# DLRM tower: embedding lookup, pairwise dots and a three-layer MLP

A Trainium2 kernel in raw Bass, and a series of changes to it. Each change is traced through the code, then its result is given.

The kernel runs the batch in rounds of 256 rows, with all five engine queues in one block ordered by explicit semaphores. GpSimd gathers rows of the tables outside `SPREAD` by indirect DMA. The seven `SPREAD` tables are fetched on TensorE instead: `spread_ids` broadcasts ids into PSUM, VectorE's `compare` turns them into `onehot`, `fetch` multiplies that with `t_hi` and `t_lo`, and ScalarE copies `fetch_ps` into `vecs`. TensorE then forms the pairwise dots per row, ScalarE and VectorE assemble `inter` and its `x_hi`/`x_lo` split, and three MLP layers follow, overlapped with the next round. Per item m, `ids_spread`, `compared`, `onehot_used` and `fetched` count the steps, with two `onehot` buffers and two halves per item.

## The kernel

This version passes the check below.

~~~python
from contextlib import ExitStack
import concourse.bass as bass
from concourse import mybir
P = 128
ALU = mybir.AluOpType
ACT = mybir.ActivationFunctionType
F32 = mybir.dt.float32
I32 = mybir.dt.int32
F16 = mybir.dt.float16
U32 = mybir.dt.uint32
F32R = mybir.dt.float32r
VECTORS = 27
SPREAD = (5, 6, 9, 14, 18, 24, 26)
ORDER = [f for f in range(VECTORS) if f not in SPREAD] + list(SPREAD)
def dlrm_tower(nc, dense, ids, tables, w1, w1_laid, b1, w2, b2, w3, out):
    B, D = dense.shape
    F = len(tables)
    N = F + 1
    H1, H2 = w1.shape[1], w2.shape[1]
    M1, M2 = H1 // P, H2 // P
    L2 = M1 * M2
    PAIRS = N * (N - 1) // 2
    R = 2 * P
    ROUNDS = B // R
    assert D == P and B % (2 * R) == 0 and w1.shape[0] == 2 * D + PAIRS and N == VECTORS
    PASSES = ROUNDS // 2
    Q = 4
    QS = P // Q
    COLS = 15
    JG = -(-COLS // Q)
    count = [min(JG, COLS - g * JG) for g in range(Q)]
    SECOND = 14
    merged = [(max(1, g * JG), min(12, g * JG + JG - 1) - max(1, g * JG) + 1) for g in range(Q)]
    HALF = QS // 2
    NA, ND = Q * Q + 1, Q * Q
    NR = N - len(SPREAD)
    groups = [list(range(a, min(a + 4, NR))) for a in range(0, NR, 4)]
    NG = len(groups)
    X = len(SPREAD)
    V = tables[SPREAD[0] - 1].shape[0]
    KT = 8
    KP = V // KT
    assert V == KP * KT and KP <= P and all(tables[f - 1].shape[0] == V for f in SPREAD)
    KH = KT // 2
    EARLY = 5
    IN_TILE, BEFORE_DOTS, AFTER_LAYER1, IN_TILE_2, AFTER_LAYER2, AFTER_LAYER3, LAST = [[k] for k in range(7)]
    ITEM_AFTER = (2, 1)
    assert X == 7
    L1 = M1 // 2 * 3 * (JG + 1)
    with ExitStack() as ctx:
        def sb(name, shape, dt=F32):
            return ctx.enter_context(nc.sbuf_tensor(name, shape, dt))
        def ps(name, shape):
            return ctx.enter_context(nc.psum_tensor(name, shape, F32))
        def sem(name):
            return ctx.enter_context(nc.semaphore(name))
        ident = sb("ident", [P, P])
        ones = sb("ones", [P, P])
        idx = [sb(f"idx{v}", [P, F], I32) for v in range(4)]
        rows = [sb(f"rows{u}", [P, NR, D]) for u in range(2)]
        vecs = [sb(f"vecs{s}", [P, 2, P, N]) for s in range(2)]
        inter = sb("inter", [P, JG + 1, P])
        x_hi = sb("x_hi", [P, JG + 1, R], F32R)
        x_lo = sb("x_lo", [P, JG + 1, R], F32R)
        w_hi = sb("w_hi", [P, JG + 1, H1], F32R)
        w_lo = sb("w_lo", [P, JG + 1, H1], F32R)
        w2_sb = sb("w2_sb", [P, M1, H2])
        w3_sb = sb("w3_sb", [P, M2])
        b1_sb = sb("b1_sb", [P, M1])
        b2_sb = sb("b2_sb", [P, M2])
        h1_sb = sb("h1_sb", [P, M1, R])
        h2_sb = sb("h2_sb", [P, M2, R])
        y_sb = sb("y_sb", [P, B // P])
        y_rows = sb("y_rows", [B // P, P])
        ids_all = h1_sb[:, 0:2, :].rearrange("p m r -> p (m r)")[:, 0:B // P * F].bitcast(I32).rearrange(
            "p (t f) -> p t f", f=F)
        w_dense2 = sb("w_dense2", [P, H1])
        ids_f = w_dense2[:, 0:B // P * X].rearrange("p (t k) -> p t k", k=X)
        ids_t = sb("ids_t", [X, B], F16)
        pick_f = vecs[0][:].rearrange("p t b n -> p (t b n)")[0:X, 0:X * P].rearrange(
            "p (k q) -> p k q", q=P)
        pick = sb("pick", [X, X, P], F16)
        row_of_i = sb("row_of_i", [P, KT], I32)
        row_of = sb("row_of", [P, KT])
        t_hi = sb("t_hi", [P, X, KT, D], F32R)
        t_lo = sb("t_lo", [P, X, KT, D], F32R)
        mask_i = sb("mask_i", [P, JG], I32)
        mask_f = sb("mask_f", [P, JG])
        mask = sb("mask", [P, JG], I32)
        SIZE = KT * D
        WP = SIZE // H1
        W_PIECES = -(-(JG + 1) // WP)
        N_PIECES = X + W_PIECES
        IN_VECS = min(X, 2 * P * N // SIZE)
        assert SIZE % H1 == 0 and X <= IN_VECS + 1 and W_PIECES == 3 and (JG + 1) % WP == 1
        def places(n):
            return slice((n - X) * WP, min((n - X + 1) * WP, JG + 1))
        def piece(n, hi):
            if n < X:
                return (t_hi if hi else t_lo)[0:KP, n].rearrange("p t d -> p (t d)")
            return (w_hi if hi else w_lo)[:, places(n), :].rearrange("p j n -> p (j n)")
        def staged_piece(n):
            if n < IN_VECS:
                return vecs[1][:].rearrange("p t b n -> p (t b n)")[0:KP, n * SIZE:(n + 1) * SIZE]
            if n < X:
                return w2_sb[:].rearrange("p m n -> p (m n)")[0:KP]
            if n < N_PIECES - 1:
                return h1_sb[:].rearrange("p m r -> p (m r)")
            return h2_sb[:].rearrange("p m r -> p (m r)")
        onehot = [[sb(f"onehot{b}_{h}", [P, KH, R], F32R) for h in range(2)] for b in range(2)]
        vec_ps = [ps(f"vec_ps{k}", [P, 512]) for k in range(2)]
        dots_ps = ps("dots_ps", [P, 2, 512])
        h1_ps = ps("h1_ps", [P, M1 // 2, R])
        h2_ps = ps("h2_ps", [P, M2, R])
        ids_ps = ps("ids_ps", [P, 512])
        fetch_ps = ps("fetch_ps", [P, 512])
        ones_set = sem("ones_set")
        ident_made = sem("ident_made")
        picks_zero = sem("picks_zero")
        picks_made = sem("picks_made")
        picks_cast = sem("picks_cast")
        rows_counted = sem("rows_counted")
        rows_cast = sem("rows_cast")
        mask_begun = sem("mask_begun")
        mask_steps = sem("mask_steps")
        ids_in = sem("ids_in")
        ids_cast = sem("ids_cast")
        ids_turned = sem("ids_turned")
        ids_ready = sem("ids_ready")
        staged = [sem(f"staged{n}") for n in range(N_PIECES)]
        hi_made = sem("hi_made")
        lo_made = sem("lo_made")
        pads_zero = sem("pads_zero")
        dense_w_in = sem("dense_w_in")
        mlp_w_in = sem("mlp_w_in")
        dense_w_sum = sem("dense_w_sum")
        x_hi_made = sem("x_hi_made")
        x_lo_made = sem("x_lo_made")
        idx_in = [sem(f"idx_in{v}") for v in range(4)]
        dense_in = [sem(f"dense_in{u}") for u in range(2)]
        gathered = [[sem(f"gathered{u}_{k}") for k in range(NG)] for u in range(2)]
        tiles_begun = sem("tiles_begun")
        transposed = sem("transposed")
        vecs_by_act = sem("vecs_by_act")
        vecs_by_dve = sem("vecs_by_dve")
        ids_spread = sem("ids_spread")
        compared = sem("compared")
        onehot_used = sem("onehot_used")
        fetched = sem("fetched")
        dots_done = sem("dots_done")
        inter_by_act = sem("inter_by_act")
        inter_by_dve = sem("inter_by_dve")
        quadrants_begun = sem("quadrants_begun")
        h1_done = sem("h1_done")
        relu1_done = sem("relu1_done")
        h2_done = sem("h2_done")
        relu2_done = sem("relu2_done")
        y_done = sem("y_done")
        y_kept = sem("y_kept")
        y_turned = sem("y_turned")
        y_ready = sem("y_ready")
        out_written = sem("out_written")
        def groups_of(tiles):
            return (tiles + 2) * NG
        def item(i, r, k):
            return i * (2 * X) + (r + 1) * X + k, ((r + 1) * X + k) % 2
        def passes(eng, step, last_step):
            step((0, 0), None)
            with eng.Fori(0, PASSES - 1) as i:
                step((i, 1), (i, 0))
                step((i + 1, 0), (i, 1))
            last_step(PASSES - 1)
        def first_half(i, r):
            return 1 if isinstance(i, int) and i == PASSES - 1 and r == 1 else 0
        def h1_half(half, spare):
            return fetch_ps[:].rearrange("p (m r) -> p m r", r=R) if spare and half else h1_ps
        def ids_at(m):
            if not isinstance(m, int) or m >= 2 * X:
                return ids_ps[:, 0:R]
            bank = (ids_ps[:], h1_ps[:].rearrange("p m r -> p (m r)"), h2_ps[:].rearrange("p m r -> p (m r)"),
                    dots_ps[:, 0, :] if m < X else ids_ps[:])[m % X // 2]
            return bank[:, m % X % 2 * R:(m % X % 2 + 1) * R]
        block = ctx.enter_context(nc.Block())
        @block.sync
        def _(sp):
            def load_idx(i, v):
                sp.dma_start(idx[v][:], ids[bass.ds(i * (4 * P) + v * P, P), :]).then_inc(idx_in[v], 16)
            def load_dense(i, v):
                u = v % 2
                sp.dma_start(rows[u][:, 0, :], dense[bass.ds(i * (4 * P) + v * P, P), :]).then_inc(dense_in[u], 16)
            load_idx(0, 0)
            sp.dma_start(ids_all, ids.rearrange("(t p) f -> p t f", p=P)).then_inc(ids_in, 16)
            for v in range(1, 4):
                load_idx(0, v)
            for v in range(2):
                load_dense(0, v)
            for n in range(N_PIECES):
                if n == X:
                    sp.wait_ge(ids_cast, X)
                    sp.wait_ge(ids_turned, 4)
                    sp.dma_start(w_dense2[:], w1[D + PAIRS:2 * D + PAIRS, :]).then_inc(dense_w_in, 16)
                if n == X + 1:
                    sp.wait_ge(hi_made, n)
                    sp.wait_ge(lo_made, n)
                if n < X:
                    src = tables[SPREAD[n] - 1].rearrange("(p t) d -> p (t d)", t=KT)
                else:
                    src = w1_laid[:, places(n).start * H1:places(n).stop * H1]
                sp.dma_start(staged_piece(n), src).then_inc(staged[n], 16)
                if n == X - 1:
                    with nc.allow_non_contiguous_dma(reason="a few hundred numbers, once"):
                        sp.dma_start(b1_sb[:], b1.rearrange("(m p) -> p m", p=P)).then_inc(mlp_w_in, 16)
                        sp.dma_start(b2_sb[:], b2.rearrange("(m p) -> p m", p=P)).then_inc(mlp_w_in, 16)
                        sp.dma_start(w3_sb[:], w3.rearrange("(m p) o -> p (m o)", p=P)).then_inc(mlp_w_in, 16)
                if n == X:
                    sp.wait_ge(hi_made, X)
                    sp.wait_ge(lo_made, X)
                    sp.dma_start(w2_sb[:], w2.rearrange("(m p) n -> p m n", p=P)).then_inc(mlp_w_in, 16)
            def refill(i, v, more):
                sp.wait_ge(transposed, i * (4 * NG) + groups_of(v + 1))
                load_dense(*((i, v + 2) if v < 2 else (i + 1, v - 2)))
                if more:
                    load_idx(i + 1, v)
            with sp.Fori(0, PASSES - 1) as i:
                for v in range(4):
                    refill(i, v, True)
            for v in range(2):
                refill(PASSES - 1, v, False)
            sp.wait_ge(y_ready, 1)
            sp.dma_start(out.rearrange("(t p) o -> t (p o)", p=P), y_rows[:]).then_inc(out_written, 16)
            sp.wait_ge(out_written, 16)
        @block.gpsimd
        def _(pool):
            def gather_tile(v):
                for k, group in enumerate(groups):
                    for s in group:
                        f = ORDER[s]
                        if f:
                            nc.gpsimd.indirect_dma_start(
                                out=rows[v % 2][:, s, :], out_offset=None, in_=tables[f - 1][:, :],
                                in_offset=bass.IndirectOffsetOnAxis(ap=idx[v][:, f - 1:f].bitcast(U32), axis=0),
                            ).then_inc(gathered[v % 2][k], 16)
            pool.iota(row_of_i[:], pattern=[[1, KT]], base=0, channel_multiplier=KT).then_inc(rows_counted, 1)
            pool.iota(mask_i[:], pattern=[[-1, JG]], base=0, channel_multiplier=1).then_inc(mask_begun, 1)
            pool.memset(ones[:], 1.0).then_inc(ones_set, 1)
            pool.memset(pick_f, 0.0).then_inc(picks_zero, 1)
            pool.wait_ge(ones_set, 1)
            pool.affine_select(out=ident[:], in_=ones[:], compare_op=ALU.is_equal, fill=0.0, base=0,
                               pattern=[[-1, P]], channel_multiplier=1).then_inc(ident_made, 1)
            pool.wait_ge(picks_zero, 1)
            pool.affine_select(out=pick_f, in_=pick_f, compare_op=ALU.not_equal, fill=1.0, base=0,
                               pattern=[[-1, X], [0, P]], channel_multiplier=1).then_inc(picks_made, 1)
            with pool.Fori(0, PASSES) as i:
                for v in range(4):
                    pool.wait_ge(idx_in[v], i * 16 + 16)
                    pool.wait_ge(transposed, i * (4 * NG) + groups_of(v - 1))
                    pool.sem_inc(tiles_begun, 1)
                    gather_tile(v)
        @block.tensor
        def _(pe):
            def transpose_rows(i, v, ks=range(NG), after=lambda k: None):
                u = v % 2
                for k in ks:
                    group = groups[k]
                    kk = v * NG + k
                    n_gathers = len([f for f in group if f])
                    pe.wait_ge(gathered[u][k], i * (32 * n_gathers) + (v // 2 + 1) * 16 * n_gathers)
                    if k == 0:
                        pe.wait_ge(dense_in[u], i * 32 + (v // 2 + 1) * 16)
                    freed = vecs_by_dve if kk % 2 else vecs_by_act
                    pe.wait_ge(freed, i * (2 * NG) + kk // 2 + 1)
                    for n, s in enumerate(group):
                        last = pe.transpose(vec_ps[kk % 2][:, n * P:(n + 1) * P], rows[u][:, s, :],
                                            ident[:])
                    last.then_inc(transposed, 1)
                    after(k)
            def dots(i, v):
                end = (v + 1) * NG
                vs = vecs[v // 2][:, v % 2]
                pe.wait_ge(vecs_by_act, i * (2 * NG) + (end + 1) // 2 + 1)
                pe.wait_ge(vecs_by_dve, i * (2 * NG) + end // 2 + 1)
                if v % 2 == 0:
                    pe.wait_ge(fetched, i * (2 * X) + (v // 2 + 1) * X)
                if not (isinstance(i, int) and i == 0 and v == 0):
                    pe.wait_ge(inter_by_act, i * (4 * NA) + v * NA)
                    pe.wait_ge(inter_by_dve, i * (4 * ND) + v * ND)
                for b in range(P):
                    q, n = b // QS, b % QS
                    o = (n % HALF) * N
                    last = pe.matmul(dots_ps[q * 32:q * 32 + N, n // HALF, o:o + N], vs[:, b, :],
                                     vs[:, b, :], start=True, stop=True)
                    if n == QS - 1:
                        last.then_inc(dots_done, 1)
            def spread_ids(round_, k, m=None):
                pe.matmul(ids_at(m), pick[:, k, :], ids_t[:, bass.ds(round_ * R, R)],
                          start=True, stop=True).then_inc(ids_spread, 1)
            def fetch(k, m, buf, for_round, halves=(0, 1)):
                for h in halves:
                    pe.wait_ge(compared, m * 2 + h + 1)
                    if h == 0 and not (isinstance(m, int) and m == 0):
                        pe.wait_ge(fetched, m)
                    first_rounds = isinstance(m, int) and m < 2 * X
                    spreads = h == 0 and k < X - 1 and not first_rounds
                    if spreads:
                        pe.wait_ge(compared, m * 2 + 2)
                    for t in range(KH):
                        for part in (t_hi, t_lo):
                            last = pe.matmul(fetch_ps[:, 0:R], part[0:KP, k, h * KH + t, :], onehot[buf][h][0:KP, t, :],
                                             start=(h == 0 and t == 0 and part is t_hi),
                                             stop=(h == 1 and t == KH - 1 and part is t_lo))
                            if spreads and t == 0 and part is t_hi:
                                spread_ids(for_round, k + 1)
                    last.then_inc(onehot_used, 1)
                    if h == 0 and first_rounds and m == X + 1:
                        pe.wait_ge(compared, m * 2 + 2)
                        for n in range(6, X):
                            spread_ids(1, n, X + n)
            def fetch_items(i, r, ks, halves=(0, 1)):
                for k in ks:
                    fetch(k, *item(i, r, k), i * 2 + r + 1, halves)
            def layer1(i, r, half, some=range(L1)):
                spare = isinstance(i, int) and i == PASSES - 1
                tiles = i * 4 + (r + 1) * 2
                bank = h1_half(half, spare)
                for n in some:
                    m, at = divmod(n, 3 * (JG + 1))
                    c0 = (half * (M1 // 2) + m) * P
                    if n == 0 and half == first_half(i, r):
                        pe.wait_ge(lo_made, N_PIECES)
                        pe.wait_ge(mlp_w_in, 64)
                        pe.wait_ge(x_hi_made, tiles)
                    if n == 2 * (JG + 1) and half == first_half(i, r):
                        pe.wait_ge(x_lo_made, tiles)
                    if n == 0 and half == 0:
                        pe.wait_ge(y_kept, i * 2 + r + 1)
                    elif n == 0 and spare:
                        pe.wait_ge(fetched, ROUNDS * X)
                    elif n == 0:
                        pe.wait_ge(relu1_done, i * (2 * M1) + r * M1 + M1 // 2)
                    if at < 2 * (JG + 1):
                        jj, w, x = at // 2, (w_hi, w_lo)[at % 2], x_hi
                    else:
                        jj, w, x = at - 2 * (JG + 1), w_hi, x_lo
                    last = pe.matmul(bank[:, m, :], w[:, jj, c0:c0 + P], x[:, jj, :],
                                     start=(at == 0), stop=(at == 3 * (JG + 1) - 1))
                    if n == L1 - 1:
                        last.then_inc(h1_done, 1)
            def layer2(i, r, some):
                for n in some:
                    m, k = n // M1, (n + first_half(i, r) * (M1 // 2)) % M1
                    if n == 0:
                        pe.wait_ge(relu1_done, i * (2 * M1) + r * M1 + M1 // 2)
                    if n == M1 // 2:
                        pe.wait_ge(relu1_done, i * (2 * M1) + (r + 1) * M1)
                    last = pe.matmul(h2_ps[:, m, :], w2_sb[:, k, m * P:(m + 1) * P],
                                     h1_sb[:, k, :], start=(n % M1 == 0), stop=(n % M1 == M1 - 1))
                    if n == L2 - 1:
                        last.then_inc(h2_done, 1)
            def layer3(i, r):
                pe.wait_ge(relu2_done, i * (2 * M2) + (r + 1) * M2)
                for t in range(R // P):
                    for k in range(M2):
                        last = pe.matmul(h1_ps[:, 0, t:t + 1], h2_sb[:, k, t * P:(t + 1) * P], w3_sb[:, k:k + 1],
                                         start=(k == 0), stop=(k == M2 - 1))
                last.then_inc(y_done, 1)
            pe.sem_inc(transposed, groups_of(0))
            pe.wait_ge(ident_made, 1)
            pe.wait_ge(ids_cast, X)
            for n, bank in enumerate((vec_ps[0], vec_ps[1], ids_ps, fetch_ps)):
                for t in range(4):
                    last = pe.transpose(bank[0:X, t * P:(t + 1) * P], ids_f[:, 4 * n + t, :], ident[:])
                last.then_inc(ids_turned, 1)
            pe.wait_ge(ids_ready, 4)
            pe.wait_ge(picks_cast, 1)
            def fetch_first(items_):
                for k in items_:
                    pe.wait_ge(hi_made, k + 1)
                    pe.wait_ge(lo_made, k + 1)
                    fetch(k, k, k % 2, 0)
            def shares(k, n):
                return range((k - 1) * n // (NG - 1), k * n // (NG - 1)) if k else range(0)
            def step(now, prev):
                i, r = now
                v = r * 2
                if prev:
                    spread_ids(i * 2 + r + 1, 0)
                    def with_layer1(k):
                        layer1(*prev, 0, shares(k, L1))
                        if k == ITEM_AFTER[0]:
                            fetch_items(i, r, IN_TILE)
                    def with_layer2(k):
                        layer2(*prev, shares(k, L2))
                        if k == ITEM_AFTER[1]:
                            fetch_items(i, r, IN_TILE_2)
                    transpose_rows(i, v, after=with_layer1)
                    fetch_items(i, r, BEFORE_DOTS)
                    dots(i, v)
                    layer1(*prev, 1)
                    fetch_items(i, r, AFTER_LAYER1)
                    transpose_rows(i, v + 1, after=with_layer2)
                    fetch_items(i, r, AFTER_LAYER2)
                    layer3(*prev)
                    fetch_items(i, r, AFTER_LAYER3)
                else:
                    for k in range(X):
                        spread_ids(0, k, k)
                    fetch_first(range(EARLY))
                    transpose_rows(i, v)
                    fetch_first(range(EARLY, X - 1))
                    for k in range(6):
                        spread_ids(1, k, X + k)
                    fetch_first([X - 1])
                    dots(i, v)
                    fetch_items(i, r, [0, 1])
                    transpose_rows(i, v + 1)
                    fetch_items(i, r, range(2, X - 2))
                dots(i, v + 1)
                fetch_items(i, r, LAST if prev else [X - 2, X - 1])
            def last_step(i):
                transpose_rows(i, 2, after=lambda k: layer1(i, 0, 0, shares(k, L1)))
                dots(i, 2)
                transpose_rows(i, 3, after=lambda k: layer1(i, 0, 1, shares(k, L1)))
                dots(i, 3)
                layer2(i, 0, range(L2))
                layer1(i, 1, 1)
                layer3(i, 0)
                layer1(i, 1, 0)
                layer2(i, 1, range(L2))
                layer3(i, 1)
            passes(pe, step, last_step)
            pe.wait_ge(y_kept, ROUNDS + 1)
            pe.transpose(h2_ps[0:B // P, 0, 0:P], y_sb[:], ident[:]).then_inc(y_turned, 1)
        def copy_vecs(eng, copy, i, v, k, done):
            kk = v * NG + k
            a, n = groups[k][0], len(groups[k])
            eng.wait_ge(transposed, i * (4 * NG) + groups_of(0) + kk + 1)
            copy(vecs[v // 2][:, v % 2, :, a:a + n].rearrange("p b f -> p f b"),
                 vec_ps[kk % 2][:, 0:n * P].rearrange("p (f b) -> p f b", f=n)).then_inc(done, 1)
        def products_of(q, a, n):
            return dots_ps[q * 32:q * 32 + N, :, 0:HALF * N].rearrange(
                "p h (s j) -> p j h s", j=N)[:, a:a + n]
        def inter_of(q, g, a, n):
            return inter[g * 32:g * 32 + N, a:a + n, q * QS:(q + 1) * QS].rearrange("p j (h s) -> p j h s", h=2)
        @block.scalar
        def _(act):
            def copy_fetched(slot, k, m):
                act.wait_ge(onehot_used, m * 2 + 2)
                nc.scalar.copy(vecs[slot][:, :, :, NR + k],
                               fetch_ps[:, 0:R].rearrange("p (t b) -> p t b", t=2)).then_inc(fetched, 1)
            def copy_items(i, r, ks):
                for k in ks:
                    copy_fetched((r + 1) % 2, k, item(i, r, k)[0])
            act.sem_inc(vecs_by_act, 1)
            def split(n):
                act.wait_ge(staged[n], 16)
                if n == N_PIECES - 1:
                    act.wait_ge(dense_w_sum, 1)
                nc.scalar.copy(piece(n, True), staged_piece(n)).then_inc(hi_made, 1)
            for n in range(X):
                split(n)
                if n >= 2:
                    copy_fetched(0, n - 2, n - 2)
            assert X - 2 == EARLY
            def take_vectors(i, v, ks=range(NG)):
                for k in ks:
                    if (v * NG + k) % 2 == 0:
                        copy_vecs(act, nc.scalar.copy, i, v, k, vecs_by_act)
            def take_products(i, v):
                if not (isinstance(i, int) and i == 0 and v == 0):
                    act.wait_ge(x_lo_made, i * 4 + v)
                for q in range(Q):
                    act.wait_ge(dots_done, i * (4 * Q) + v * Q + q + 1)
                    for g in range(Q):
                        nc.scalar.copy(inter_of(q, g, 0, count[g]),
                                       products_of(q, g * JG, count[g])).then_inc(inter_by_act, 1)
                nc.scalar.copy(inter[:, JG, :], vecs[v // 2][:, v % 2, :, 0]).then_inc(inter_by_act, 1)
            def split_input(i, v):
                act.wait_ge(inter_by_act, i * (4 * NA) + (v + 1) * NA)
                act.wait_ge(inter_by_dve, i * (4 * ND) + (v + 1) * ND)
                nc.scalar.copy(x_hi[:, :, (v % 2) * P:(v % 2 + 1) * P], inter[:]).then_inc(x_hi_made, 1)
            def rectify(i, r, what):
                if what < 2:
                    act.wait_ge(mlp_w_in, 64)
                    act.wait_ge(h1_done, i * 4 + r * 2 + what + 1)
                    what = abs(what - first_half(i, r))
                    bank = h1_half(what, isinstance(i, int) and i == PASSES - 1)
                    for m in range(M1 // 2):
                        k = what * (M1 // 2) + m
                        nc.scalar.activation(h1_sb[:, k, :], bank[:, m, :], ACT.Relu,
                                             bias=b1_sb[:, k:k + 1]).then_inc(relu1_done, 1)
                else:
                    act.wait_ge(h2_done, i * 2 + r + 1)
                    for m in range(M2):
                        nc.scalar.activation(h2_sb[:, m, :], h2_ps[:, m, :], ACT.Relu,
                                             bias=b2_sb[:, m:m + 1]).then_inc(relu2_done, 1)
            def step(now, prev):
                i, r = now
                v = r * 2
                if prev:
                    take_vectors(i, v, range(ITEM_AFTER[0] + 1))
                    copy_items(i, r, IN_TILE)
                    take_vectors(i, v, range(ITEM_AFTER[0] + 1, NG))
                    rectify(*prev, 0)
                    copy_items(i, r, BEFORE_DOTS)
                else:
                    take_vectors(i, v)
                    for k in range(EARLY, X):
                        copy_fetched(0, k, k)
                    split(X)
                    act.wait_ge(lo_made, X)
                take_products(i, v)
                if prev:
                    rectify(*prev, 1)
                split_input(i, v)
                if prev:
                    copy_items(i, r, AFTER_LAYER1)
                    take_vectors(i, v + 1, range(ITEM_AFTER[1] + 1))
                    copy_items(i, r, IN_TILE_2)
                    take_vectors(i, v + 1, range(ITEM_AFTER[1] + 1, NG))
                    rectify(*prev, 2)
                else:
                    copy_items(i, r, [0, 1])
                    take_vectors(i, v + 1)
                    for n in range(X + 1, N_PIECES):
                        split(n)
                copy_items(i, r, AFTER_LAYER2 + AFTER_LAYER3 if prev else range(2, X - 2))
                take_products(i, v + 1)
                split_input(i, v + 1)
                copy_items(i, r, LAST if prev else [X - 2, X - 1])
            def last_step(i):
                take_vectors(i, 2)
                rectify(i, 0, 0)
                take_products(i, 2)
                take_vectors(i, 3)
                rectify(i, 0, 1)
                split_input(i, 2)
                take_products(i, 3)
                split_input(i, 3)
                rectify(i, 0, 2)
                for what in range(3):
                    rectify(i, 1, what)
            passes(act, step, last_step)
        @block.vector
        def _(dve):
            def compare(m, buf, halves=(0, 1)):
                for h in halves:
                    if h == 0:
                        dve.wait_ge(ids_spread, m // X * X + min(X, (m % X // 2 + 1) * 2)
                                    if isinstance(m, int) and m < 2 * X else m + 1)
                    if not (isinstance(m, int) and m < 2):
                        dve.wait_ge(onehot_used, m * 2 - 3 + h)
                    dve.tensor_tensor(
                        onehot[buf][h][0:KP],
                        ids_at(m)[0:KP].rearrange("p (o r) -> p o r", o=1).to_broadcast([KP, KH, R]),
                        row_of[0:KP, h * KH:(h + 1) * KH].rearrange("p (t o) -> p t o", o=1).to_broadcast([KP, KH, R]),
                        ALU.is_equal).then_inc(compared, 1)
            def compare_items(i, r, ks):
                for k in ks:
                    compare(*item(i, r, k))
            dve.sem_inc(vecs_by_dve, 1)
            dve.sem_inc(y_kept, 1)
            dve.wait_ge(ids_in, 16)
            for k, f in enumerate(SPREAD):
                dve.tensor_copy(ids_f[:, :, k], ids_all[:, :, f - 1]).then_inc(ids_cast, 1)
            dve.wait_ge(rows_counted, 1)
            dve.tensor_copy(row_of[:], row_of_i[:]).then_inc(rows_cast, 1)
            dve.wait_ge(picks_made, 1)
            dve.tensor_copy(pick[:], pick_f).then_inc(picks_cast, 1)
            for n, bank in enumerate((vec_ps[0], vec_ps[1], ids_ps, fetch_ps)):
                dve.wait_ge(ids_turned, n + 1)
                dve.tensor_copy(ids_t[:, n * 512:(n + 1) * 512], bank[0:X, :]).then_inc(ids_ready, 1)
            dve.wait_ge(rows_cast, 1)
            def split(n):
                dve.wait_ge(hi_made, n + 1)
                dve.tensor_tensor(piece(n, False), staged_piece(n), piece(n, True).bitcast(F32),
                                  ALU.subtract).then_inc(lo_made, 1)
            def make_mask():
                dve.wait_ge(mask_begun, 1)
                dve.tensor_copy(mask_f[:], mask_i[:]).then_inc(mask_steps, 1)
                dve.wait_ge(mask_steps, 1)
                for g in range(Q):
                    mine = slice(g * 32, (g + 1) * 32)
                    dve.tensor_scalar(mask_f[mine], mask_f[mine], -float(g * (32 + JG) + SECOND // 2), None,
                                      ALU.add).then_inc(mask_steps, 1)
                dve.wait_ge(mask_steps, Q + 1)
                dve.tensor_tensor(mask_f[:], mask_f[:], mask_f[:], ALU.mult).then_inc(mask_steps, 1)
                dve.wait_ge(mask_steps, Q + 2)
                dve.tensor_scalar(mask[:], mask_f[:], 40.0, None, ALU.is_gt).then_inc(mask_steps, 1)
                dve.wait_ge(mask_steps, Q + 3)
                dve.memset(inter[:], 0.0).then_inc(pads_zero, 1)
            for k in range(X):
                split(k)
                if k < EARLY:
                    compare(k, k % 2)
                if k == 1:
                    make_mask()
            def split_weights(pieces):
                for n in pieces:
                    if n == N_PIECES - 1:
                        dve.wait_ge(dense_w_in, 16)
                        dve.wait_ge(staged[n], 16)
                        dense_part = staged_piece(n)
                        dve.tensor_tensor(dense_part, dense_part, w_dense2[:], ALU.add).then_inc(dense_w_sum, 1)
                    split(n)
            def take_vectors(i, v, ks=range(NG)):
                for k in ks:
                    if (v * NG + k) % 2 == 1:
                        copy_vecs(dve, dve.tensor_copy, i, v, k, vecs_by_dve)
            def merge_products(i, v):
                for q in range(Q):
                    dve.wait_ge(inter_by_act, i * (4 * NA) + v * NA + (q + 1) * Q)
                    dve.sem_inc(quadrants_begun, 1)
                    for g, (c, n) in enumerate(merged):
                        a = c - g * JG
                        dve.copy_predicated(
                            inter_of(q, g, a, n),
                            mask[g * 32:g * 32 + N, a:a + n].rearrange("p (j h s) -> p j h s", h=1, s=1).to_broadcast(
                                [N, n, 2, HALF]),
                            products_of(q, c + SECOND, n)).then_inc(inter_by_dve, 1)
            def split_input(i, v):
                dve.wait_ge(x_hi_made, i * 4 + v + 1)
                mine = slice((v % 2) * P, (v % 2 + 1) * P)
                dve.tensor_tensor(x_lo[:, :, mine], inter[:], x_hi[:, :, mine].bitcast(F32),
                                  ALU.subtract).then_inc(x_lo_made, 1)
            def keep_y(i, r):
                dve.wait_ge(y_done, i * 2 + r + 1)
                dve.tensor_copy(y_sb[:, bass.ds(i * 4 + r * 2, 2)], h1_ps[:, 0, 0:2]).then_inc(y_kept, 1)
            def step(now, prev):
                i, r = now
                v = r * 2
                if prev:
                    compare(*item(i, r, 0), [0])
                    take_vectors(i, v, range(0, 2))
                    compare(*item(i, r, 0), [1])
                    compare_items(i, r, [1])
                    take_vectors(i, v, range(2, NG))
                    compare_items(i, r, [2])
                    merge_products(i, v)
                    compare_items(i, r, [3])
                    take_vectors(i, v + 1, range(0, 2))
                    compare_items(i, r, [4])
                    take_vectors(i, v + 1, range(2, NG))
                    compare_items(i, r, [5])
                    split_input(i, v)
                    keep_y(*prev)
                    compare_items(i, r, [6])
                else:
                    take_vectors(i, v)
                    for m in range(EARLY, X + 1):
                        compare(m, m % 2)
                    split_weights([X])
                    merge_products(i, v)
                    split_input(i, v)
                    compare_items(i, r, [1, 2])
                    take_vectors(i, v + 1)
                    compare_items(i, r, [3, 4])
                    split_weights(range(X + 1, N_PIECES))
                    compare_items(i, r, range(5, X - 1))
                merge_products(i, v + 1)
                split_input(i, v + 1)
                if not prev:
                    compare_items(i, r, [X - 1])
            def last_step(i):
                take_vectors(i, 2)
                merge_products(i, 2)
                take_vectors(i, 3)
                split_input(i, 2)
                merge_products(i, 3)
                split_input(i, 3)
                keep_y(i, 0)
                keep_y(i, 1)
            passes(dve, step, last_step)
            dve.wait_ge(y_turned, 1)
            dve.tensor_copy(y_rows[:], h2_ps[0:B // P, 0, 0:P]).then_inc(y_ready, 1)
TABLES = [f"tbl_{f}" for f in range(26)]
INPUTS = ["r_dense_features", "ids", *TABLES, "W_top1", "b_top1", "W_top2", "b_top2", "W_top3"]
def columns_of_pairs():
    pairs = {}
    for c in range(15):
        for i in range(VECTORS):
            if 0 < (i - c) % VECTORS <= 13:
                pairs[i, c] = c
            elif 1 <= c <= 12 and i != c + 14:
                pairs[i, c] = c + 14
    assert len({frozenset(p) for p in ((i, j) for (i, _), j in pairs.items())}) == len(pairs) == 351
    return pairs
def lay_out_w1(w1):
    import numpy as np
    n, d, quadrants = VECTORS, 128, 4
    laid = np.zeros((128, 5, w1.shape[1]), w1.dtype)
    for (i, c), j in columns_of_pairs().items():
        g, jj = divmod(c, 4)
        a, b = sorted((ORDER[i], ORDER[j]))
        laid[32 * g + i, jj] = w1[d + a * n - a * (a + 1) // 2 + b - a - 1]
    laid[:, 4] = w1[:d]
    return laid.reshape(128, -1)
def kernel(**inputs):
    import numpy as np
    import concourse.bacc as bacc
    from concourse.bass_utils import run_bass_kernel_spmd
    nc = bacc.Bacc("TRN2", target_bir_lowering=False, num_devices=1)
    given = {name: np.ascontiguousarray(inputs[name]) for name in INPUTS}
    given["W_top1_laid"] = lay_out_w1(given["W_top1"])
    arrays, aps = {}, {}
    for name, a in given.items():
        arrays[f"in_{name}"] = a
        aps[name] = nc.dram_tensor(f"in_{name}", a.shape, mybir.dt.from_np(a.dtype), kind="ExternalInput").ap()
    batch = aps["r_dense_features"].shape[0]
    out = nc.dram_tensor("out", (batch, 1), F32, kind="ExternalOutput").ap()
    dlrm_tower(nc, aps["r_dense_features"], aps["ids"], [aps[t] for t in TABLES], aps["W_top1"],
               aps["W_top1_laid"], aps["b_top1"], aps["W_top2"], aps["b_top2"], aps["W_top3"], out)
    r = run_bass_kernel_spmd(nc, [arrays], core_ids=[0])
    return r.results[0]["out"]
~~~

## The check

Each version is built for the chip and then run in the instruction-level simulator with its race detector on. The run must end, and the outputs must be finite and agree with the reference within bounds. A version can fail by a data race (a PSUM bank conflict among them), a semaphore race, a deadlock, NaN or inf, wrong values, a read of memory that it has not written, or a refusal by the build. The simulator fills memory that was never written with NaN and refuses most reads of bytes that still belong to an earlier tile.

## Change 1, to the kernel above

~~~diff
--- before.py
+++ after.py
@@ -44,6 +44,8 @@
     KH = KT // 2
     EARLY = 5
     IN_TILE, BEFORE_DOTS, AFTER_LAYER1, IN_TILE_2, AFTER_LAYER2, AFTER_LAYER3, LAST = [[k] for k in range(7)]
+    BY_ACT = (1, 3)
+    BANKS = [(0, 0), (1, 0), (0, 1), (1, 1), (2, 0), (2, 1), (3, 0), (3, 1)][:X]
     ITEM_AFTER = (2, 1)
     assert X == 7
     L1 = M1 // 2 * 3 * (JG + 1)
@@ -84,6 +86,7 @@
         row_of = sb("row_of", [P, KT])
         t_hi = sb("t_hi", [P, X, KT, D], F32R)
         t_lo = sb("t_lo", [P, X, KT, D], F32R)
+        minus_row = sb("minus_row", [P, KT])
         mask_i = sb("mask_i", [P, JG], I32)
         mask_f = sb("mask_f", [P, JG])
         mask = sb("mask", [P, JG], I32)
@@ -145,6 +148,9 @@
         vecs_by_dve = sem("vecs_by_dve")
         ids_spread = sem("ids_spread")
         compared = sem("compared")
+        places_seen = sem("places_seen")
+        compared_by_act = sem("compared_by_act")
+        rows_negated = sem("rows_negated")
         onehot_used = sem("onehot_used")
         fetched = sem("fetched")
         dots_done = sem("dots_done")
@@ -177,9 +183,14 @@
         def ids_at(m):
             if not isinstance(m, int) or m >= 2 * X:
                 return ids_ps[:, 0:R]
+            bank, place = BANKS[m % X]
             bank = (ids_ps[:], h1_ps[:].rearrange("p m r -> p (m r)"), h2_ps[:].rearrange("p m r -> p (m r)"),
-                    dots_ps[:, 0, :] if m < X else ids_ps[:])[m % X // 2]
-            return bank[:, m % X % 2 * R:(m % X % 2 + 1) * R]
+                    dots_ps[:, 0, :] if m < X else ids_ps[:])[bank]
+            return bank[:, place * R:(place + 1) * R]
+        def spreads_before(m):
+            if not isinstance(m, int) or m >= 2 * X:
+                return m + 1
+            return m // X * X + max(n for n in range(X) if BANKS[n][0] == BANKS[m % X][0]) + 1
         block = ctx.enter_context(nc.Block())
         @block.sync
         def _(sp):
@@ -297,6 +308,8 @@
             def fetch(k, m, buf, for_round, halves=(0, 1)):
                 for h in halves:
                     pe.wait_ge(compared, m * 2 + h + 1)
+                    if isinstance(m, int) and m < 2 * X and m % X in BY_ACT:
+                        pe.wait_ge(compared_by_act, (m // X * len(BY_ACT) + BY_ACT.index(m % X)) * 2 + h + 1)
                     if h == 0 and not (isinstance(m, int) and m == 0):
                         pe.wait_ge(fetched, m)
                     first_rounds = isinstance(m, int) and m < 2 * X
@@ -311,7 +324,7 @@
                             if spreads and t == 0 and part is t_hi:
                                 spread_ids(for_round, k + 1)
                     last.then_inc(onehot_used, 1)
-                    if h == 0 and first_rounds and m == X + 1:
+                    if h == 0 and first_rounds and m == X + 2:
                         pe.wait_ge(compared, m * 2 + 2)
                         for n in range(6, X):
                             spread_ids(1, n, X + n)
@@ -456,11 +469,35 @@
                 if n == N_PIECES - 1:
                     act.wait_ge(dense_w_sum, 1)
                 nc.scalar.copy(piece(n, True), staged_piece(n)).then_inc(hi_made, 1)
-            for n in range(X):
+            def compare(m, h, nth):
+                if h == 0:
+                    act.wait_ge(ids_spread, spreads_before(m))
+                if m >= 2:
+                    act.wait_ge(onehot_used, m * 2 - 3 + h)
+                mine = onehot[m % 2][h]
+                for t in range(KH):
+                    nc.scalar.activation(mine[0:KP, t, :], ids_at(m)[0:KP], ACT.Abs,
+                                         bias=minus_row[0:KP, h * KH + t:h * KH + t + 1]).then_inc(places_seen, 1)
+                act.wait_ge(places_seen, nth * KH)
+                nc.scalar.activation(mine[0:KP], mine[0:KP].bitcast(F32), ACT.Relu, bias=ones[0:KP, 0:1],
+                                     scale=-1.0).then_inc(compared_by_act, 1)
+            split(0)
+            split(1)
+            act.wait_ge(rows_negated, 1)
+            compare(1, 0, 1)
+            compare(1, 1, 2)
+            split(2)
+            split(3)
+            copy_fetched(0, 0, 0)
+            split(4)
+            compare(3, 0, 3)
+            copy_fetched(0, 1, 1)
+            compare(3, 1, 4)
+            copy_fetched(0, 2, 2)
+            for n in range(5, X):
                 split(n)
-                if n >= 2:
-                    copy_fetched(0, n - 2, n - 2)
-            assert X - 2 == EARLY
+            for k in range(3, EARLY):
+                copy_fetched(0, k, k)
             def take_vectors(i, v, ks=range(NG)):
                 for k in ks:
                     if (v * NG + k) % 2 == 0:
@@ -519,11 +556,17 @@
                     take_vectors(i, v + 1, range(ITEM_AFTER[1] + 1, NG))
                     rectify(*prev, 2)
                 else:
+                    compare(X + 1, 0, 5)
+                    compare(X + 1, 1, 6)
                     copy_items(i, r, [0, 1])
                     take_vectors(i, v + 1)
+                    compare(X + 3, 0, 7)
+                    copy_items(i, r, [2])
+                    compare(X + 3, 1, 8)
+                    copy_items(i, r, [3])
                     for n in range(X + 1, N_PIECES):
                         split(n)
-                copy_items(i, r, AFTER_LAYER2 + AFTER_LAYER3 if prev else range(2, X - 2))
+                copy_items(i, r, AFTER_LAYER2 + AFTER_LAYER3 if prev else range(4, X - 2))
                 take_products(i, v + 1)
                 split_input(i, v + 1)
                 copy_items(i, r, LAST if prev else [X - 2, X - 1])
@@ -543,10 +586,12 @@
         @block.vector
         def _(dve):
             def compare(m, buf, halves=(0, 1)):
+                if isinstance(m, int) and m < 2 * X and m % X in BY_ACT:
+                    dve.sem_inc(compared, 2)
+                    return
                 for h in halves:
                     if h == 0:
-                        dve.wait_ge(ids_spread, m // X * X + min(X, (m % X // 2 + 1) * 2)
-                                    if isinstance(m, int) and m < 2 * X else m + 1)
+                        dve.wait_ge(ids_spread, spreads_before(m))
                     if not (isinstance(m, int) and m < 2):
                         dve.wait_ge(onehot_used, m * 2 - 3 + h)
                     dve.tensor_tensor(
@@ -570,6 +615,7 @@
                 dve.wait_ge(ids_turned, n + 1)
                 dve.tensor_copy(ids_t[:, n * 512:(n + 1) * 512], bank[0:X, :]).then_inc(ids_ready, 1)
             dve.wait_ge(rows_cast, 1)
+            dve.tensor_scalar(minus_row[:], row_of[:], -1.0, None, ALU.mult).then_inc(rows_negated, 1)
             def split(n):
                 dve.wait_ge(hi_made, n + 1)
                 dve.tensor_tensor(piece(n, False), staged_piece(n), piece(n, True).bitcast(F32),
~~~

The change gives the items in `BY_ACT` of the first two rounds to ScalarE, which builds their `onehot` with Abs and Relu, reorders the id places through `BANKS`, and moves a late `spread_ids`. Two things are to be checked: whether `compared` reaches each count only after every earlier VectorE comparison has finished, and whether item X + 6 is spread into `ids_ps` only after that bank's readers have finished.

In VectorE's split loop, `split(0)` is followed by the two `tensor_tensor` halves of item 0, then `split(1)`, then item 1. Item 1 is in `BY_ACT`, so its `compare` is only `dve.sem_inc(compared, 2)`. That is a sequencer instruction, and the Trainium skill (PSUM — Partial Sum Buffer) states that the sequencer waits for earlier instructions to be dispatched, not completed. `compared` can therefore reach 2 while item 0's halves still sit in VectorE's queue.

TensorE's `fetch` of item 0 needs `hi_made` and `lo_made` at 1, which `split(0)` supplies ahead of the comparison, and `compared` at 1. For m = 0 it skips the `fetched` wait. Its first matmul reads `onehot[0][0]` before anything has written it.

Under `BANKS`, second-round items 7 and 9 read `ids_ps`, and item 13 is spread there at `compared` 20. The unwritten `onehot` of item 0 is met first.

Verdict: it reads memory that it has not written, or goes out of bounds.

Result: the version read memory that it had not written, or went out of bounds.

~~~text
RuntimeError: Attempt to read data for sbuf tensor onehot0_0 (id: 40) accessed memory that's uninitialized
~~~

## Change 2, to the kernel above

~~~diff
--- before.py
+++ after.py
@@ -44,6 +44,8 @@
     KH = KT // 2
     EARLY = 5
     IN_TILE, BEFORE_DOTS, AFTER_LAYER1, IN_TILE_2, AFTER_LAYER2, AFTER_LAYER3, LAST = [[k] for k in range(7)]
+    BY_ACT = (1, 3)
+    BANKS = [(0, 0), (1, 0), (0, 1), (1, 1), (2, 0), (2, 1), (3, 0), (3, 1)][:X]
     ITEM_AFTER = (2, 1)
     assert X == 7
     L1 = M1 // 2 * 3 * (JG + 1)
@@ -84,6 +86,7 @@
         row_of = sb("row_of", [P, KT])
         t_hi = sb("t_hi", [P, X, KT, D], F32R)
         t_lo = sb("t_lo", [P, X, KT, D], F32R)
+        minus_row = sb("minus_row", [P, KT])
         mask_i = sb("mask_i", [P, JG], I32)
         mask_f = sb("mask_f", [P, JG])
         mask = sb("mask", [P, JG], I32)
@@ -145,6 +148,9 @@
         vecs_by_dve = sem("vecs_by_dve")
         ids_spread = sem("ids_spread")
         compared = sem("compared")
+        places_seen = sem("places_seen")
+        compared_by_act = sem("compared_by_act")
+        rows_negated = sem("rows_negated")
         onehot_used = sem("onehot_used")
         fetched = sem("fetched")
         dots_done = sem("dots_done")
@@ -177,9 +183,14 @@
         def ids_at(m):
             if not isinstance(m, int) or m >= 2 * X:
                 return ids_ps[:, 0:R]
+            bank, place = BANKS[m % X]
             bank = (ids_ps[:], h1_ps[:].rearrange("p m r -> p (m r)"), h2_ps[:].rearrange("p m r -> p (m r)"),
-                    dots_ps[:, 0, :] if m < X else ids_ps[:])[m % X // 2]
-            return bank[:, m % X % 2 * R:(m % X % 2 + 1) * R]
+                    dots_ps[:, 0, :] if m < X else ids_ps[:])[bank]
+            return bank[:, place * R:(place + 1) * R]
+        def spreads_before(m):
+            if not isinstance(m, int) or m >= 2 * X:
+                return m + 1
+            return m // X * X + max(n for n in range(X) if BANKS[n][0] == BANKS[m % X][0]) + 1
         block = ctx.enter_context(nc.Block())
         @block.sync
         def _(sp):
@@ -297,6 +308,8 @@
             def fetch(k, m, buf, for_round, halves=(0, 1)):
                 for h in halves:
                     pe.wait_ge(compared, m * 2 + h + 1)
+                    if isinstance(m, int) and m < 2 * X and m % X in BY_ACT:
+                        pe.wait_ge(compared_by_act, (m // X * len(BY_ACT) + BY_ACT.index(m % X)) * 2 + h + 1)
                     if h == 0 and not (isinstance(m, int) and m == 0):
                         pe.wait_ge(fetched, m)
                     first_rounds = isinstance(m, int) and m < 2 * X
@@ -456,11 +469,35 @@
                 if n == N_PIECES - 1:
                     act.wait_ge(dense_w_sum, 1)
                 nc.scalar.copy(piece(n, True), staged_piece(n)).then_inc(hi_made, 1)
-            for n in range(X):
+            def compare(m, h, nth):
+                if h == 0:
+                    act.wait_ge(ids_spread, spreads_before(m))
+                if m >= 2:
+                    act.wait_ge(onehot_used, m * 2 - 3 + h)
+                mine = onehot[m % 2][h]
+                for t in range(KH):
+                    nc.scalar.activation(mine[0:KP, t, :], ids_at(m)[0:KP], ACT.Abs,
+                                         bias=minus_row[0:KP, h * KH + t:h * KH + t + 1]).then_inc(places_seen, 1)
+                act.wait_ge(places_seen, nth * KH)
+                nc.scalar.activation(mine[0:KP], mine[0:KP].bitcast(F32), ACT.Relu, bias=ones[0:KP, 0:1],
+                                     scale=-1.0).then_inc(compared_by_act, 1)
+            split(0)
+            split(1)
+            act.wait_ge(rows_negated, 1)
+            compare(1, 0, 1)
+            compare(1, 1, 2)
+            split(2)
+            split(3)
+            copy_fetched(0, 0, 0)
+            split(4)
+            compare(3, 0, 3)
+            copy_fetched(0, 1, 1)
+            compare(3, 1, 4)
+            copy_fetched(0, 2, 2)
+            for n in range(5, X):
                 split(n)
-                if n >= 2:
-                    copy_fetched(0, n - 2, n - 2)
-            assert X - 2 == EARLY
+            for k in range(3, EARLY):
+                copy_fetched(0, k, k)
             def take_vectors(i, v, ks=range(NG)):
                 for k in ks:
                     if (v * NG + k) % 2 == 0:
@@ -519,11 +556,17 @@
                     take_vectors(i, v + 1, range(ITEM_AFTER[1] + 1, NG))
                     rectify(*prev, 2)
                 else:
+                    compare(X + 1, 0, 5)
+                    compare(X + 1, 1, 6)
                     copy_items(i, r, [0, 1])
                     take_vectors(i, v + 1)
+                    compare(X + 3, 0, 7)
+                    copy_items(i, r, [2])
+                    compare(X + 3, 1, 8)
+                    copy_items(i, r, [3])
                     for n in range(X + 1, N_PIECES):
                         split(n)
-                copy_items(i, r, AFTER_LAYER2 + AFTER_LAYER3 if prev else range(2, X - 2))
+                copy_items(i, r, AFTER_LAYER2 + AFTER_LAYER3 if prev else range(4, X - 2))
                 take_products(i, v + 1)
                 split_input(i, v + 1)
                 copy_items(i, r, LAST if prev else [X - 2, X - 1])
@@ -543,10 +586,13 @@
         @block.vector
         def _(dve):
             def compare(m, buf, halves=(0, 1)):
+                if isinstance(m, int) and m < 2 * X and m % X in BY_ACT:
+                    dve.wait_ge(compared, m * 2)
+                    dve.sem_inc(compared, 2)
+                    return
                 for h in halves:
                     if h == 0:
-                        dve.wait_ge(ids_spread, m // X * X + min(X, (m % X // 2 + 1) * 2)
-                                    if isinstance(m, int) and m < 2 * X else m + 1)
+                        dve.wait_ge(ids_spread, spreads_before(m))
                     if not (isinstance(m, int) and m < 2):
                         dve.wait_ge(onehot_used, m * 2 - 3 + h)
                     dve.tensor_tensor(
@@ -570,6 +616,7 @@
                 dve.wait_ge(ids_turned, n + 1)
                 dve.tensor_copy(ids_t[:, n * 512:(n + 1) * 512], bank[0:X, :]).then_inc(ids_ready, 1)
             dve.wait_ge(rows_cast, 1)
+            dve.tensor_scalar(minus_row[:], row_of[:], -1.0, None, ALU.mult).then_inc(rows_negated, 1)
             def split(n):
                 dve.wait_ge(hi_made, n + 1)
                 dve.tensor_tensor(piece(n, False), staged_piece(n), piece(n, True).bitcast(F32),
~~~

The change moves the `BY_ACT` comparisons of the first two rounds to ScalarE, rearranges the id places through `BANKS`, and has VectorE wait before its `sem_inc` on `compared`. Two things are to be checked: whether every comparison reading the `ids_ps` bank has finished when `fetch` spreads item X + 6 there, and whether each `compared` count implies that all earlier VectorE comparisons have finished.

`BANKS` places second-round items 7 and 9 in `ids_ps`, 8 and 10 in `h1_ps`, and `ids_at` sends item 13 (X + 6) to columns 0 to 255 of `ids_ps`. `fetch` spreads item 13 at `m == X + 1`, item 8, after `pe.wait_ge(compared, m * 2 + 2)`, a count of 18. Items 0 to 8 make exactly 18; item 9 brings 19 and 20. VectorE takes item 9 right after item 8, and its second half needs `onehot_used` at 16, which `fetch` of item 7 supplies. It then reads columns 256 to 511 of `ids_ps` with nothing holding TensorE's write behind it. The columns differ, but the Trainium skill (PSUM — Partial Sum Buffer) says two engines collide on one bank and quadrant whatever bytes they touch.

For a `BY_ACT` item, `dve.wait_ge(compared, m * 2)` precedes the `sem_inc`: item 8 adds its 2 only at 16, after all halves of items 0 to 7. The counts are truthful, but a truthful 18 does not cover item 9's read of `ids_ps`.

Verdict: it fails with a data race.

Result: the version failed with a data race.

~~~text
PsumBankConflict: PSUM bank conflict (core 0): PE WRITE(ids_ps) and the earlier DVE READ(ids_ps) both use PSUM bank 6, partitions 0-31, and nothing orders them: the earlier instruction is DVE instruction #63 and engine PE is only synchronized with DVE instructions through #60. Two engines may not access one 2048-byte PSUM bank within the same 32-partition quadrant at the same time, reads included and whether or not their bytes overlap (here partitions 0-124 on DVE and 0-127 on PE): the bank is one single-ported RAM per partition and the hardware does not arbitrate. On trn2 the NEFF runs to completion and NRT reports TRAINIUM_NC_ERROR_TYPE_PSUM_COLLISION (NRT_EXEC_COMPLETED_WITH_ERR, code 1004), a colliding read can return corrupted data and a colliding Activation or DVE write is mostly dropped; measured for every pairing of a PE write, an Activation read or write and a DVE read or write in one block, clean across quadrants and across banks. Order the two with a semaphore wait, or put them on different banks. (neuron-cc's scheduler fences such pairs, in a pass concourse does not run; Tile serializes the accesses to each PSUM bank.)
[cut]
~~~

## Change 3, to the kernel above

~~~diff
--- before.py
+++ after.py
@@ -569,31 +569,28 @@
             for n, bank in enumerate((vec_ps[0], vec_ps[1], ids_ps, fetch_ps)):
                 dve.wait_ge(ids_turned, n + 1)
                 dve.tensor_copy(ids_t[:, n * 512:(n + 1) * 512], bank[0:X, :]).then_inc(ids_ready, 1)
+            dve.wait_ge(mask_begun, 1)
+            dve.tensor_copy(mask_f[:], mask_i[:]).then_inc(mask_steps, 1)
+            dve.wait_ge(mask_steps, 1)
+            for g in range(Q):
+                mine = slice(g * 32, (g + 1) * 32)
+                dve.tensor_scalar(mask_f[mine], mask_f[mine], -float(g * (32 + JG) + SECOND // 2), None,
+                                  ALU.add).then_inc(mask_steps, 1)
+            dve.wait_ge(mask_steps, Q + 1)
+            dve.tensor_tensor(mask_f[:], mask_f[:], mask_f[:], ALU.mult).then_inc(mask_steps, 1)
+            dve.wait_ge(mask_steps, Q + 2)
+            dve.tensor_scalar(mask[:], mask_f[:], 40.0, None, ALU.is_gt).then_inc(mask_steps, 1)
+            dve.wait_ge(mask_steps, Q + 3)
             dve.wait_ge(rows_cast, 1)
+            dve.memset(inter[:], 0.0).then_inc(pads_zero, 1)
             def split(n):
                 dve.wait_ge(hi_made, n + 1)
                 dve.tensor_tensor(piece(n, False), staged_piece(n), piece(n, True).bitcast(F32),
                                   ALU.subtract).then_inc(lo_made, 1)
-            def make_mask():
-                dve.wait_ge(mask_begun, 1)
-                dve.tensor_copy(mask_f[:], mask_i[:]).then_inc(mask_steps, 1)
-                dve.wait_ge(mask_steps, 1)
-                for g in range(Q):
-                    mine = slice(g * 32, (g + 1) * 32)
-                    dve.tensor_scalar(mask_f[mine], mask_f[mine], -float(g * (32 + JG) + SECOND // 2), None,
-                                      ALU.add).then_inc(mask_steps, 1)
-                dve.wait_ge(mask_steps, Q + 1)
-                dve.tensor_tensor(mask_f[:], mask_f[:], mask_f[:], ALU.mult).then_inc(mask_steps, 1)
-                dve.wait_ge(mask_steps, Q + 2)
-                dve.tensor_scalar(mask[:], mask_f[:], 40.0, None, ALU.is_gt).then_inc(mask_steps, 1)
-                dve.wait_ge(mask_steps, Q + 3)
-                dve.memset(inter[:], 0.0).then_inc(pads_zero, 1)
             for k in range(X):
                 split(k)
                 if k < EARLY:
                     compare(k, k % 2)
-                if k == 1:
-                    make_mask()
             def split_weights(pieces):
                 for n in pieces:
                     if n == N_PIECES - 1:
@@ -609,7 +606,6 @@
             def merge_products(i, v):
                 for q in range(Q):
                     dve.wait_ge(inter_by_act, i * (4 * NA) + v * NA + (q + 1) * Q)
-                    dve.sem_inc(quadrants_begun, 1)
                     for g, (c, n) in enumerate(merged):
                         a = c - g * JG
                         dve.copy_predicated(
~~~

The change builds `mask` and zeroes `inter` before the split loop instead of inside it, and removes the `sem_inc` on `quadrants_begun` from `merge_products`. Two things are to be checked: whether each `copy_predicated` still starts only after its `inter_by_act` wait is met, and whether the first write of `inter` in `take_products` is ordered after the `memset`.

In `merge_products`, `dve.wait_ge(inter_by_act, i * (4 * NA) + v * NA + (q + 1) * Q)` now stands directly before the four `copy_predicated` of quadrant q. For the first tile it asks for 4, 8, 12 and 16, and ScalarE makes four increments per quadrant. The wait holds the first `copy_predicated`, and VectorE's queue is strict FIFO, so the other three come behind it. All four start after ScalarE's copies of that quadrant.

The mask chain increments `mask_steps` once for the copy, four times for the quadrants, once for the square and once for `is_gt`, seven in all. Its waits at 1, `Q + 1`, `Q + 2` and `Q + 3` separate each step from the next. The `memset` of `inter` follows, ahead of `split(0)` in the same queue. ScalarE executes `act.wait_ge(lo_made, X)` before its first `take_products`, and `lo_made` reaches 7 only when `split(6)` has completed, many VectorE instructions after the `memset`. ScalarE's first write of `inter` therefore lands on zeroed memory, and the `rows_cast` wait still precedes every `compare`.

Verdict: it passes the check.

Result: the version passed the check.

## Change 4, to the kernel above

~~~diff
--- before.py
+++ after.py
@@ -44,6 +44,8 @@
     KH = KT // 2
     EARLY = 5
     IN_TILE, BEFORE_DOTS, AFTER_LAYER1, IN_TILE_2, AFTER_LAYER2, AFTER_LAYER3, LAST = [[k] for k in range(7)]
+    BY_ACT = (1, 3)
+    BANKS = [(0, 0), (1, 0), (0, 1), (1, 1), (2, 0), (2, 1), (3, 0), (3, 1)][:X]
     ITEM_AFTER = (2, 1)
     assert X == 7
     L1 = M1 // 2 * 3 * (JG + 1)
@@ -84,6 +86,7 @@
         row_of = sb("row_of", [P, KT])
         t_hi = sb("t_hi", [P, X, KT, D], F32R)
         t_lo = sb("t_lo", [P, X, KT, D], F32R)
+        minus_row = sb("minus_row", [P, KT])
         mask_i = sb("mask_i", [P, JG], I32)
         mask_f = sb("mask_f", [P, JG])
         mask = sb("mask", [P, JG], I32)
@@ -145,6 +148,9 @@
         vecs_by_dve = sem("vecs_by_dve")
         ids_spread = sem("ids_spread")
         compared = sem("compared")
+        places_seen = sem("places_seen")
+        compared_by_act = sem("compared_by_act")
+        rows_negated = sem("rows_negated")
         onehot_used = sem("onehot_used")
         fetched = sem("fetched")
         dots_done = sem("dots_done")
@@ -177,9 +183,14 @@
         def ids_at(m):
             if not isinstance(m, int) or m >= 2 * X:
                 return ids_ps[:, 0:R]
+            bank, place = BANKS[m % X]
             bank = (ids_ps[:], h1_ps[:].rearrange("p m r -> p (m r)"), h2_ps[:].rearrange("p m r -> p (m r)"),
-                    dots_ps[:, 0, :] if m < X else ids_ps[:])[m % X // 2]
-            return bank[:, m % X % 2 * R:(m % X % 2 + 1) * R]
+                    dots_ps[:, 0, :] if m < X else ids_ps[:])[bank]
+            return bank[:, place * R:(place + 1) * R]
+        def spreads_before(m):
+            if not isinstance(m, int) or m >= 2 * X:
+                return m + 1
+            return m // X * X + max(n for n in range(X) if BANKS[n][0] == BANKS[m % X][0]) + 1
         block = ctx.enter_context(nc.Block())
         @block.sync
         def _(sp):
@@ -297,6 +308,8 @@
             def fetch(k, m, buf, for_round, halves=(0, 1)):
                 for h in halves:
                     pe.wait_ge(compared, m * 2 + h + 1)
+                    if isinstance(m, int) and m < 2 * X and m % X in BY_ACT:
+                        pe.wait_ge(compared_by_act, (m // X * len(BY_ACT) + BY_ACT.index(m % X)) * 2 + h + 1)
                     if h == 0 and not (isinstance(m, int) and m == 0):
                         pe.wait_ge(fetched, m)
                     first_rounds = isinstance(m, int) and m < 2 * X
@@ -311,7 +324,7 @@
                             if spreads and t == 0 and part is t_hi:
                                 spread_ids(for_round, k + 1)
                     last.then_inc(onehot_used, 1)
-                    if h == 0 and first_rounds and m == X + 1:
+                    if h == 0 and first_rounds and m == X + 2:
                         pe.wait_ge(compared, m * 2 + 2)
                         for n in range(6, X):
                             spread_ids(1, n, X + n)
@@ -456,11 +469,35 @@
                 if n == N_PIECES - 1:
                     act.wait_ge(dense_w_sum, 1)
                 nc.scalar.copy(piece(n, True), staged_piece(n)).then_inc(hi_made, 1)
-            for n in range(X):
+            def compare(m, h, nth):
+                if h == 0:
+                    act.wait_ge(ids_spread, spreads_before(m))
+                if m >= 2:
+                    act.wait_ge(onehot_used, m * 2 - 3 + h)
+                mine = onehot[m % 2][h]
+                for t in range(KH):
+                    nc.scalar.activation(mine[0:KP, t, :], ids_at(m)[0:KP], ACT.Abs,
+                                         bias=minus_row[0:KP, h * KH + t:h * KH + t + 1]).then_inc(places_seen, 1)
+                act.wait_ge(places_seen, nth * KH)
+                nc.scalar.activation(mine[0:KP], mine[0:KP].bitcast(F32), ACT.Relu, bias=ones[0:KP, 0:1],
+                                     scale=-1.0).then_inc(compared_by_act, 1)
+            split(0)
+            split(1)
+            act.wait_ge(rows_negated, 1)
+            compare(1, 0, 1)
+            compare(1, 1, 2)
+            split(2)
+            split(3)
+            copy_fetched(0, 0, 0)
+            split(4)
+            compare(3, 0, 3)
+            copy_fetched(0, 1, 1)
+            compare(3, 1, 4)
+            copy_fetched(0, 2, 2)
+            for n in range(5, X):
                 split(n)
-                if n >= 2:
-                    copy_fetched(0, n - 2, n - 2)
-            assert X - 2 == EARLY
+            for k in range(3, EARLY):
+                copy_fetched(0, k, k)
             def take_vectors(i, v, ks=range(NG)):
                 for k in ks:
                     if (v * NG + k) % 2 == 0:
@@ -519,11 +556,17 @@
                     take_vectors(i, v + 1, range(ITEM_AFTER[1] + 1, NG))
                     rectify(*prev, 2)
                 else:
+                    compare(X + 1, 0, 5)
+                    compare(X + 1, 1, 6)
                     copy_items(i, r, [0, 1])
                     take_vectors(i, v + 1)
+                    compare(X + 3, 0, 7)
+                    copy_items(i, r, [2])
+                    compare(X + 3, 1, 8)
+                    copy_items(i, r, [3])
                     for n in range(X + 1, N_PIECES):
                         split(n)
-                copy_items(i, r, AFTER_LAYER2 + AFTER_LAYER3 if prev else range(2, X - 2))
+                copy_items(i, r, AFTER_LAYER2 + AFTER_LAYER3 if prev else range(4, X - 2))
                 take_products(i, v + 1)
                 split_input(i, v + 1)
                 copy_items(i, r, LAST if prev else [X - 2, X - 1])
@@ -543,10 +586,13 @@
         @block.vector
         def _(dve):
             def compare(m, buf, halves=(0, 1)):
+                if isinstance(m, int) and m < 2 * X and m % X in BY_ACT:
+                    dve.wait_ge(compared, m * 2)
+                    dve.sem_inc(compared, 2)
+                    return
                 for h in halves:
                     if h == 0:
-                        dve.wait_ge(ids_spread, m // X * X + min(X, (m % X // 2 + 1) * 2)
-                                    if isinstance(m, int) and m < 2 * X else m + 1)
+                        dve.wait_ge(ids_spread, spreads_before(m))
                     if not (isinstance(m, int) and m < 2):
                         dve.wait_ge(onehot_used, m * 2 - 3 + h)
                     dve.tensor_tensor(
@@ -570,6 +616,7 @@
                 dve.wait_ge(ids_turned, n + 1)
                 dve.tensor_copy(ids_t[:, n * 512:(n + 1) * 512], bank[0:X, :]).then_inc(ids_ready, 1)
             dve.wait_ge(rows_cast, 1)
+            dve.tensor_scalar(minus_row[:], row_of[:], -1.0, None, ALU.mult).then_inc(rows_negated, 1)
             def split(n):
                 dve.wait_ge(hi_made, n + 1)
                 dve.tensor_tensor(piece(n, False), staged_piece(n), piece(n, True).bitcast(F32),
~~~

The change moves the `BY_ACT` comparisons of the first two rounds to ScalarE, lays out id places by `BANKS`, spreads item X + 6 after the first half of item X + 2, and adds a `compared` wait before VectorE's `sem_inc`. Two things are to be checked: whether the waits among `fetch`, both `compare` functions and `copy_fetched` contain no cycle, and whether item X + 6 enters `ids_ps` only after that bank's readers finish.

TensorE issues all seven first-round spreads before any `fetch`, so ScalarE's `compare(1, 0, 1)` gets `ids_spread` 4. `compare(3, 0, 3)` needs `onehot_used` 3, from `fetch` of item 1, which needs `compared` 3, `compared_by_act` 1 and `fetched` 1. VectorE's `sem_inc`, `compare(1, 0, 1)` and `copy_fetched(0, 0, 0)` supply these earlier. Item 8 needs 13 and 14 from item 6; item 10 needs 17 and 18 from item 8. `copy_items(i, r, [2])`, between item 10's halves, needs `fetch` of item 9, whose `onehot` VectorE writes. `dve.wait_ge(compared, m * 2)` looks at 2, 6, 16 and 20, all from earlier items. Apart from the wait for `ids_spread` 4, each of these waits points to an earlier item or an earlier step of its own item. TensorE's wait for `compared` 20 inside half 0 of item 9 needs VectorE's second half of that item, which needs only `onehot_used` 16, from item 7, so no circle closes.

Items 7 and 9 are the second-round readers of `ids_ps` ahead of item 13, both on VectorE. At `m == X + 2` TensorE waits for `compared` 20, which is items 0 to 9 complete. Item 10 adds its 2 only after 20 is reached, so it cannot stand in for item 9. Item 13 enters the bank after both readers.

Verdict: it passes the check.

Result: the version passed the check.

## Change 5, on top of change 3

~~~diff
--- before.py
+++ after.py
@@ -551,7 +551,7 @@
                         dve.wait_ge(onehot_used, m * 2 - 3 + h)
                     dve.tensor_tensor(
                         onehot[buf][h][0:KP],
-                        ids_at(m)[0:KP].rearrange("p (o r) -> p o r", o=1).to_broadcast([KP, KH, R]),
+                        ids_ps[0:KP, 0:R].rearrange("p (o r) -> p o r", o=1).to_broadcast([KP, KH, R]),
                         row_of[0:KP, h * KH:(h + 1) * KH].rearrange("p (t o) -> p t o", o=1).to_broadcast([KP, KH, R]),
                         ALU.is_equal).then_inc(compared, 1)
             def compare_items(i, r, ks):
@@ -606,6 +606,7 @@
             def merge_products(i, v):
                 for q in range(Q):
                     dve.wait_ge(inter_by_act, i * (4 * NA) + v * NA + (q + 1) * Q)
+                    dve.sem_inc(quadrants_begun, 1)
                     for g, (c, n) in enumerate(merged):
                         a = c - g * JG
                         dve.copy_predicated(
~~~

The change makes `compare` read `ids_ps[0:KP, 0:R]` for every item instead of `ids_at(m)`, and puts a `sem_inc` on `quadrants_begun` into `merge_products`. Two things are to be checked: whether the columns `compare` reads hold the ids that `spread_ids` wrote for that same item in every round, and whether no `spread_ids` writes those columns while a comparison still reads them.

`spread_ids(0, k, k)` writes through `ids_at(m)`: item 0 to columns 0 to 255 of `ids_ps`, item 1 to its upper columns, items 2 and 3 to `h1_ps`, 4 and 5 to `h2_ps`, 6 to `dots_ps`. `compare` now reads `ids_ps[0:KP, 0:R]` for all of them, so first-round items 1 to 6 are matched against another item's ids. Those wrong values show only when the outputs are compared, after the run.

Item 6's comparison has moved onto the `ids_ps` bank as well. VectorE issues items 5, 6 and 7 in turn, and item 6's second half needs `ids_spread` 7 and `onehot_used` 10, which `fetch` of item 4 supplies. TensorE's `fetch_first(range(EARLY, X - 1))` waits for `compared` 12, covering items 0 to 5, and then issues `spread_ids(1, 0, 7)` into `ids_ps`. Counts 13 and 14, item 6's own, are asked for only in the later `fetch_first([X - 1])`. TensorE's write and VectorE's read therefore meet unordered on one bank and quadrant, during the run and before any output is judged.

Verdict: it fails with a data race.

Result: the version failed with a data race.

~~~text
PsumBankConflict: PSUM bank conflict (core 0): PE WRITE(ids_ps) and the earlier DVE READ(ids_ps) both use PSUM bank 6, partitions 0-31, and nothing orders them: the earlier instruction is DVE instruction #44 and engine PE is only synchronized with DVE instructions through #42. Two engines may not access one 2048-byte PSUM bank within the same 32-partition quadrant at the same time, reads included and whether or not their bytes overlap (here partitions 0-124 on DVE and 0-127 on PE): the bank is one single-ported RAM per partition and the hardware does not arbitrate. On trn2 the NEFF runs to completion and NRT reports TRAINIUM_NC_ERROR_TYPE_PSUM_COLLISION (NRT_EXEC_COMPLETED_WITH_ERR, code 1004), a colliding read can return corrupted data and a colliding Activation or DVE write is mostly dropped; measured for every pairing of a PE write, an Activation read or write and a DVE read or write in one block, clean across quadrants and across banks. Order the two with a semaphore wait, or put them on different banks. (neuron-cc's scheduler fences such pairs, in a pass concourse does not run; Tile serializes the accesses to each PSUM bank.)
[cut]
~~~

## Change 6, on top of change 4

~~~diff
--- before.py
+++ after.py
@@ -308,8 +308,6 @@
             def fetch(k, m, buf, for_round, halves=(0, 1)):
                 for h in halves:
                     pe.wait_ge(compared, m * 2 + h + 1)
-                    if isinstance(m, int) and m < 2 * X and m % X in BY_ACT:
-                        pe.wait_ge(compared_by_act, (m // X * len(BY_ACT) + BY_ACT.index(m % X)) * 2 + h + 1)
                     if h == 0 and not (isinstance(m, int) and m == 0):
                         pe.wait_ge(fetched, m)
                     first_rounds = isinstance(m, int) and m < 2 * X
~~~

The change removes from `fetch` the TensorE wait on `compared_by_act` for the `BY_ACT` items of the first two rounds, leaving the wait on `compared`. Two things are to be checked: whether the matmuls on those items' `onehot` start only after ScalarE's Relu has written it, and whether `spread_ids` refills the id banks only after ScalarE's Abs reads of them have finished.

Item 10 (X + 3) is built by ScalarE in two halves, with item 9's copy, `copy_items(i, r, [2])`, between `compare(X + 3, 0, 7)` and `compare(X + 3, 1, 8)`. VectorE waits for `compared` 20 and adds 2, so 22 says nothing of ScalarE's work. The remaining tie is `fetched` at 10, from item 9's copy. ScalarE's queue is strict FIFO (the Trainium skill, PSUM — Partial Sum Buffer), so that copy comes after half 0 and before half 1. TensorE's matmuls on half 1 pass at `compared` 22 and read `onehot[0][1]`, unordered against that half's four Abs writes and its Relu. Items 1, 3 and 8 stay ordered: `fetched` 1, 3 and 8 come from copies queued behind both of their halves.

`spread_ids` refills `h1_ps` with items 8 and 10 after `fetch` of item 5, which needs `fetched` 5. Item 4's copy sits behind `compare(3, 1, 4)` on ScalarE, so the Abs reads of items 1 and 3 are finished. The unordered access is the one on `onehot[0][1]`, where TensorE can multiply leftover or half-built contents.

Verdict: it fails with a data race.

Result: the version failed with a data race.

~~~text
RaceCondition: Single-core race (core 0)
READ(onehot0_1) without proper synchronization with prior op WRITE(onehot0_1) which is Activation instruction #77, but this READ is only synchronized with Activation instructions through #76.
Prior Instruction I-3040 : ACT Activation wait:S[onehot_used]>=18 out=[dt.float32r@onehot0_1_set:[[1024, 125], [1, 256]]] in=[dt.float32@h1_ps_set+256:[[512, 125], [1, 256]], dt.float32@minus_row_set+4:[[8, 125], [1, 1]], 1, 0] func=ActivationFunctionType.Abs  update:S[places_seen]++1
Current Instruction I-882 :  PE Matmult wait:S[compared]>=22 out=[dt.float32@fetch_ps_set:[[512, 128], [1, 256]]] in=[dt.float32r@onehot0_1_set:[[1024, 125], [1, 256]], dt.float32r@t_hi_set+3584:[[7168, 125], [1, 128]]] start_tensor_calc=False stop_tensor_calc=False tile_size=(128, 128) tile_position=(0, 0) 
~~~
